# Causal multi-head attention with relative position bias, then a feed-forward block

A Trainium2 kernel in raw Bass, and a series of changes to it. Each change is traced through the code, then its result is given.

The kernel runs eight groups of four heads, two batches of 1024 tokens, as separate instruction streams on PE, ACT, DVE, Pool and the sync queue, ordered only by counted semaphores. For each group, 39 "units" on PE write raw scores or transposes into the `SM` banks of PSUM, and DVE reduces them to row maxima, which the sync queue moves into extra rows of `QA`. In twelve steps per group PE then forms scores in `ST`, ACT exponentiates them into `PT`, and PE accumulates values and denominators in `OV`, which ACT copies to `OT`. The sync queue gathers `OT` into `NUM` and `DEN`, and a tail of tasks, part of it threaded into the last group, does normalisation, output projection, residual and feed-forward. Banks are reused between phases, so each new writer awaits a count that shows the previous reader is done.

## The inputs

The reference program's inputs, by name, type and shape:

~~~text
L0_attn_x: float32 [2, 1024, 128]
L0_attn_Wq: float32 [128, 128]
L0_attn_bq: float32 [128]
L0_attn_Wk: float32 [128, 128]
L0_attn_bk: float32 [128]
L0_attn_Wv: float32 [128, 128]
L0_attn_bv: float32 [128]
L0_attn_Wo: float32 [128, 128]
L0_attn_bo: float32 [128]
L0_attn_rel_emb: float32 [32, 16]
L0_ffn_router_w: float32 [8, 128]
L0_ffn_router_b: float32 [8]
L0_ffn_w1: float32 [8, 128, 512]
L0_ffn_b1: float32 [8, 512]
L0_ffn_w2: float32 [8, 512, 128]
L0_ffn_b2: float32 [8, 128]
L0_ffn_gamma: float32 [128]
L0_ffn_beta: float32 [128]
~~~

## The kernel

This version passes the check below. Parts that the changes do not touch are left out, as marked.

~~~python
from contextlib import ExitStack
import numpy as np
import concourse.bass as bass
from concourse import mybir
F32 = mybir.dt.float32
BF16 = mybir.dt.bfloat16
FP16 = mybir.dt.float16
ALU = mybir.AluOpType
ACT = mybir.ActivationFunctionType
AX = mybir.AxisListType
B, N, D, H, HD = 2, 1024, 128, 16, 8
F = 512
NBUCKET, MAXDIST = 32, 128
SCALE = float(HD) ** -0.5
EPS = 1e-5
TILES = B * N // 128
TPB = N // 128
HG = 4
GPB = H // HG
G = B * GPB
NPART = 3
ROWS = NPART * NPART * HD
KS = 96
MROW = 96
KST = MROW + 2
IC = 512
NEG = -1.0e30
BSC = 64.0
LSC = 2048.0
MASK16 = -60000.0
BW = 384
NEARU = 240
STEPS = [(ic, jb) for ic in range(N // IC) for jb in range(4 * (ic + 1))]
NSTEP = len(STEPS)
FIRST_STEP = {ic: STEPS.index((ic, 0)) for ic in range(N // IC)}
def step_cols(ic, jb):
    off = max(0, jb * 128 - ic * IC)
    return off, IC - off
def s_units():
    out = []
    for ib in range(TPB):
        if ib >= 2:
            w = (ib - 1) * 128
            pieces = [(0, min(w, 512), 0)] + ([(512, w - 512, 1)] if w > 512 else [])
            for j0, pw, piece in pieces:
                nh = min(HG, 512 // pw)
                for h0 in range(0, HG, nh):
                    out.append(("far", ib, list(range(h0, h0 + nh)), j0, pw, piece))
        nh = HG if ib == 0 else 2
        for h0 in range(0, HG, nh):
            out.append(("near", ib, list(range(h0, h0 + nh))))
        if ib == 3:
            split0 = len(out) - 1
    out.insert(split0 + 4, ("m", 0))
    out.append(("m", 1))
    return out, split0
UNITS, SPLIT0 = s_units()
NU = len(UNITS)
NSM = 3
SPLIT = {SPLIT0: 0, NU - 2: 1}
assert NU % NSM == 0
NEAR0, NEAR1 = 176, 240
def near_cols(ic, jb):
    i0 = ic * IC + step_cols(ic, jb)[0]
    out = []
    for c, n in enumerate((NEAR0, NEAR1)):
        end = min(jb * 128 + n, (ic + 1) * IC)
        if end > i0:
            out.append((c, i0 - jb * 128 + 64 - 64 * c, end - i0))
    return out
def unit_cost(u):
    if u[0] == "m":
        return 200
    if u[0] == "far":
        return len(u[2]) * u[4] + 60
    return len(u[2]) * ((128 if u[1] == 0 else 256) + 75)
# ... lines 77 to 95 left out
NEXT_UNITS, OWN_UNITS = places()
RECIP_AFTER = (6, 14, 22, 30)
OWN0 = 22
def places0():
    own, out = {}, {}
    slots = [(s, pos) for s in range(FIRST_STEP[1] - 1) for pos in range(3)]
    for u in range(OWN0, NU - 1):
        own.setdefault(slots[(u - OWN0) * len(slots) // (NU - 1 - OWN0)], []).append(u)
    own[slots[-1]].append(NU - 1)
    out[slots[-1]] = list(range(FIRST0))
    slots = [(s, pos) for s in range(FIRST_STEP[1] - 1, NSTEP) for pos in range(3)]
    for u in range(FIRST0, NEXT0):
        out.setdefault(slots[(u - FIRST0) * len(slots) // (NEXT0 - FIRST0)], []).append(u)
    return out, own
# ... lines 110 to 112 left out
WITHIN = [("y", 0), ("t", 0), ("h0", 0), ("y", 1), ("h1", 0), ("t", 1), ("h2", 0), ("h3", 0),
          ("h0", 1), ("h1", 1)]
WITHIN_AT = {1: 0, 4: 1, 5: 2, 6: 4, 8: 5, 9: 6, 10: 8, 11: 9}
AFTER = [("y", 2), ("o", 0), ("h2", 1), ("h3", 1), ("t", 2), ("o", 1), ("h0", 2), ("h1", 2), ("h2", 2),
# ... lines 117 to 119 left out
LAST_BANK = BANKS2[-1]
assert LAST_BANK == 1
def tasks_at(s):
    if s not in WITHIN_AT:
        return range(0)
    later = [v for k, v in WITHIN_AT.items() if k > s]
    return range(WITHIN_AT[s], min(later) if later else len(WITHIN))
def last_on_bank(n):
    return next((m for m in range(n - 1, -1, -1) if BANKS2[m] == BANKS2[n]), None)
def wait_apart(eng, semaphore, value):
    if not isinstance(value, int):
        value = eng.to_reg(value)
        eng.wait_ge(semaphore, 1)
    eng.wait_ge(semaphore, value)
def build(nc, x, early, late, vectors, table, out):
    ctx = ExitStack()
    with ctx:
        def sb(name, shape, dt=F32):
            return ctx.enter_context(nc.sbuf_tensor(name, shape, dt))
        def sem(name):
            return ctx.enter_context(nc.semaphore(name))
        X = sb("X", [128, TILES, D])
        XN = sb("XN", [128, TILES, D])
        xnT = sb("xnT", [128, B, N])
        QS = sb("QS", [128, B, 2, NPART, N], BF16)
        QA = sb("QA", [128, 2, 2, HG, IC], BF16)
        KA = sb("KA", [128, 2, 2, HG, IC], BF16)
        TT = sb("TT", [128, 2, HG, NEARU], FP16)
        NB = sb("NB", [128, 2, HG, 256], BF16)
        NBH = sb("NBH", [128, H, 256], BF16)
        VA = sb("VA", [128, G, TPB, HG * HD])
        VG = sb("VG", [128, 2, TPB, HG, 2 * HD])
        PT = sb("PT", [128, 3, HG, IC])
        OT = sb("OT", [128, G, N])
        FM = sb("FM", [128, TPB, HG, 3])
        NM = sb("NM", [128, 2, 16])
        NMR = sb("NMR", [128, 2, 16])
        MC = sb("MC", [128, 2, 4, 2, HG], BF16)
        mrow = sb("mrow", [8, 2, IC], BF16)
        junk = sb("junk", [128, NSM, HG, 256], BF16)
        idb = sb("idb", [128, 128], BF16)
        flb = sb("flb", [128, 64 + 128], BF16)
        warm = sb("warm", [128, 1])
        tmp4 = sb("tmp4", [128, TILES])
        early_s = sb("early_s", [128, 5 * D + 64 + 8])
        wq_s, wk_s, wv_s, idf = (early_s[:, i * D:(i + 1) * D] for i in range(4))
# ... lines 166 to 182 left out
        U = sb("U", [128, 2, IC])
        Z = sb("Z", [128, 2, IC])
# ... lines 185 to 189 left out
        tT = work[:, 10 * IC:12 * IC].rearrange("p (c n) -> p c n", c=2)
        hid = [work[:, 0:4 * IC],
               KA[:, 0:1, :, :, :].rearrange("p o c h n -> p (o c h n)").bitcast(F32)]
        R = PT[:, 1:3, :, :]
        rev = PT[:, 0, :, :].rearrange("p h n -> p (h n)").bitcast(BF16).rearrange("p (h c) -> p h c", c=256)
        NUM, DEN = XN, xnT
        ps = ctx.enter_context(nc.psum_tensor("ps", [128, 8, 512], F32))
        ST = ps[:, 0:4, :].rearrange("p (b h) n -> p b h n", b=2)
        SM = ps[:, 4:4 + NSM, :]
        OV = ps[:, 7, :]
        qk_d = nc.dram_tensor("qk_scratch", (2, 2, NPART * G, HG * HD, IC), BF16, kind="Internal")
        f16_d = nc.dram_tensor("f16_scratch", (H, 2, BW), FP16, kind="Internal")
        fr_d = nc.dram_tensor("fr_scratch", (H, BW), BF16, kind="Internal")
        s_x = [sem(f"s_x{b}") for b in range(B)]
        s_w = sem("s_w")
        s_zero = sem("s_zero")
# ... lines 206 to 243 left out
        NW = 3
        block = ctx.enter_context(nc.Block())
        @block.sync
        def _(sp):
# ... lines 248 to 255 left out
            GN = HG * HD * IC
            QN, CN = 2 * NPART * G * GN, NPART * G * GN
            def store_q(b, c):
                sp.wait_ge(s_q3[b], c * 2 + 1)
                sp.dma_start(bass.AP(qk_d, c * CN + b * GPB * GN, [[IC, 128], [G * GN, NPART], [1, IC]]),
                             QS[:, b, 0, :, c * IC:(c + 1) * IC]).then_inc(s_qst[b][c], 16)
            def store_k(b, c):
                sp.wait_ge(s_q3[b], c * 2 + 2)
                for a in range(NPART):
                    sp.dma_start(bass.AP(qk_d, QN + c * CN + (b * GPB * NPART + a) * GN,
                                         [[NPART * GN, GPB], [IC, HG * HD], [1, IC]]),
                                 QS[:, b, 1, a, c * IC:(c + 1) * IC]).then_inc(s_qst[b][c], 16)
            def load_half(g, p, c):
                rows_q = [[0, NPART], [HG * IC, HD], [1, HG * IC]]
                rows_k = [[0, NPART], [HG * IC, NPART * HD], [1, HG * IC]]
                for a in range(NPART):
                    sp.dma_start(QA[24 * a:24 * a + 24, p, c, :, :].rearrange("r h n -> r (h n)"),
                                 bass.AP(qk_d, g * GN + (c * CN + a * G * GN), rows_q)).then_inc(s_ldqk[p][c], 16)
                sp.dma_start(KA[0:ROWS, p, c, :, :].rearrange("r h n -> r (h n)"),
                             bass.AP(qk_d, g * (NPART * GN) + (QN + c * CN), rows_k)).then_inc(s_ldqk[p][c], 16)
            def load_tt(hg, p):
                for part in range(2):
                    sp.dma_start(TT[64 * part:64 * part + 64, p, :, :],
                                 bass.AP(f16_d, hg * (HG * 2 * BW) + part * BW, [[1, 64], [2 * BW, HG], [1, NEARU]])
                                 ).then_inc(s_ldt[p], 16)
            def move_m(p, half, g):
                wait_apart(sp, s_smf, NU * g + (NU - 1 if half else UNITS.index(("m", 0))) + NSM + 1)
                for part in range(2):
                    sp.dma_start(QA[MROW + part:MROW + part + 1, p, half, :, :],
                                 mrow[4 * part:4 * part + 4, half, :]).then_inc(s_md[half], 16)
            def gather(g, c0, c1, done):
                b, hg = g // GPB, g % GPB
                num = NUM[:, b * TPB:(b + 1) * TPB, :].rearrange("p t d -> p (t d)")
                for h in range(HG):
                    r0 = 32 * hg + HD * h
                    sp.dma_start(DEN[r0:r0 + HD, b, c0:c1], OT[32 * h + HD:32 * h + 2 * HD, g, c0:c1]).then_inc(done, 16)
                for h in range(HG):
                    r0 = 32 * hg + HD * h
                    sp.dma_start(num[r0:r0 + HD, c0:c1], OT[32 * h:32 * h + HD, g, c0:c1]).then_inc(done, 16)
            store_q(0, 0)
            sp.wait_ge(s_f, 1)
# ... lines 297 to 320 left out
            def gather_all(g):
                sp.wait_ge(s_ov, 2 + 2 * (g + 1))
                gather(g, 0, N, s_g[g // GPB])
            def load(g, hg, p, sums=()):
# ... lines 325 to 327 left out
                move_m(1 - p, 0, g + 1)
                sp.wait_ge(s_str, 2 * NSTEP * g + 2 * (FIRST_STEP[1] + 4))
                load_half(g + 2, p, 0)
                for k in sums[1:]:
# ... lines 332 to 346 left out
            for c in range(2):
                sp.wait_ge(s_ov, 2 + 2 * (G - 1) + c + 1)
                gather(G - 1, c * IC, (c + 1) * IC, s_g[2 + c])
            ov = out.rearrange("b (t p) d -> p (b t) d", p=128)
# ... lines 351 to 357 left out
        def _(pool):
# ... lines 359 to 363 left out
            pool.wait_ge(s_zero, 3)
            nc.gpsimd.memset(VG[:, :, :, :, :], 1.0).then_inc(s_zero, 1)
            nc.gpsimd.memset(junk[:, :, :, :], 0.0).then_inc(s_zero, 1)
            nc.gpsimd.memset(mhalf[:, :], -0.5).then_inc(s_p2, 1)
            def copy_v(g, p):
                nc.gpsimd.tensor_copy(VG[:, p, :, :, 0:HD],
                                      VA[:, bass.ds(g, 1), :, :].rearrange("p o t (h d) -> p (o t) h d", d=HD)
                                      ).then_inc(s_vg, 1)
            def copy_nb(hg, p):
                nc.gpsimd.tensor_copy(NB[:, p, :, :], NBH[:, bass.ds(HG * hg, HG), :]).then_inc(s_nb, 1)
            pool.wait_ge(s_zero, 5)
            pool.wait_ge(s_v, TPB)
            copy_v(0, 0)
            copy_v(1, 1)
            for k in range(4):
                c, qk = k // 2, k % 2
                q = QS[:, 1, qk, :, c * IC:(c + 1) * IC]
                pool.wait_ge(s_r, k + 1)
                nc.gpsimd.tensor_copy(q[:, 1, :], R[:, 1, k, :]).then_inc(s_p0, 1)
                pool.wait_ge(s_p0, k + 1)
                nc.gpsimd.tensor_tensor(q[:, 2, :], R[:, 1, k, :], q[:, 1, :], ALU.subtract).then_inc(s_q3[1], 1)
            for done in s_nbh:
                pool.wait_ge(done, 4)
            copy_nb(1, 1)
            pool.wait_ge(s_w, 16 * NW)
# ... lines 389 to 399 left out
            def own(ins):
                np2[0] += 1
                ins.then_inc(s_p2, 1)
                pool.wait_ge(s_p2, np2[0])
            def rstd(c, dst, ready, done, n):
                pool.wait_ge(ready, n)
                v = tmp4[:, 4 * c:4 * c + 4]
                own(nc.gpsimd.tensor_scalar(v, mv[:, 4 * c:4 * c + 4, 1], EPS, None, ALU.add))
                nc.gpsimd.tensor_tensor(dst[:, 4 * c:4 * c + 4], v, mhalf[:, :], ALU.pow).then_inc(done, 1)
            def add_rows(c):
                pool.wait_ge(e_pe["t"], c + 1)
                t = T2[c].rearrange("p (t d) -> p t d", d=D)
                nc.gpsimd.tensor_tensor(t, t, rows[:, 4:5, :].broadcast_to([128, 4, D]), ALU.add).then_inc(e_tb, 1)
                x1 = X1[:, 4 * c:4 * c + 4, :]
                nc.gpsimd.tensor_tensor(x1, x1, rows[:, 3:4, :].broadcast_to([128, 4, D]), ALU.add).then_inc(e_xb, 1)
# ... lines 415 to 428 left out
        def _(act):
            act.wait_ge(s_w, 16 * NW)
            nc.scalar.activation(warm[:, :], cols[:, 3:4], ACT.Sqrt).then_inc(s_warm, 1)
            def turned(b):
                for half in range(2):
                    act.wait_ge(s_tp, TASK["T", b, half] + 1)
                    nc.scalar.copy(xnT[:, b, half * IC:(half + 1) * IC], ps[:, BANK["T", b, half], :]).then_inc(s_xt, 1)
            def first_parts(b):
                for c in range(2):
                    for qk in range(2):
                        act.wait_ge(s_tp, TASK["QK"[qk], b, c] + 1)
                        nc.scalar.activation(QS[:, b, qk, 0, c * IC:(c + 1) * IC], ps[:, BANK["QK"[qk], b, c], :],
                                             ACT.Identity, bias=cols[:, qk:qk + 1]).then_inc(s_q1, 1)
            def deviation(b):
                act.wait_ge(s_var, b + 1)
                nc.scalar.activation(sd[:, b * TPB:(b + 1) * TPB], mv[:, b * TPB:(b + 1) * TPB, 1], ACT.Sqrt,
                                     bias=cols[:, 3:4]).then_inc(s_sd, 1)
# ... lines 446 to 449 left out
            for i in range(0, 8, 2):
                act.wait_ge(s_flip, i + 1)
                nc.scalar.copy(NBH[:, 2 * i:2 * i + 2, :],
                               ps[:, 6, :].rearrange("p (h c) -> p h c", c=256)).then_inc(s_nbh[0], 1)
            turned(1)
            first_parts(1)
            act.wait_ge(s_warm, 1)
            nc.scalar.activation(warm[:, :], cols[:, 3:4], ACT.Exp).then_inc(s_warm, 1)
            def exps(g, s):
                off, w = step_cols(*STEPS[s])
                for q in range(2):
                    act.wait_ge(s_str, 2 * NSTEP * g + 2 * s + q + 1)
                    if q == 0:
                        act.wait_ge(s_pv, NSTEP * g + s + 1)
                    nc.scalar.activation(PT[:, s % 3, 2 * q:2 * q + 2, off:off + w],
                                         ST[:, q, :, off:off + w], ACT.Exp).then_inc(s_exp, 1)
            def sums(g, ic):
                act.wait_ge(s_pv, NSTEP * g + 3 + (NSTEP if ic else FIRST_STEP[1]))
                nc.scalar.copy(OT[:, bass.ds(g, 1), ic * IC:(ic + 1) * IC].rearrange("p o n -> p (o n)"),
                               OV[:, :]).then_inc(s_ov, 1)
            def group(g, last=False):
                for s in range(NSTEP):
                    if s + 1 < NSTEP:
                        exps(g, s + 1)
                    elif not last:
                        exps(g + 1, 0)
                    if s == FIRST_STEP[1] - 1:
                        sums(g, 0)
                    if last:
                        for n in tasks_at(s):
                            task(n)
                sums(g, 1)
            def task(n):
                kind, c = TASKS2[n]
                bank = ps[:, BANKS2[n], :]
                if kind == "t":
                    act.wait_ge(e_pe["t"], c + 1)
                    nc.scalar.copy(tT[:, c % 2, :], bank).then_inc(e_tTs, 1)
                elif kind[0] == "h":
                    f = int(kind[1])
                    act.wait_ge(e_pe["h"], h_count(n))
                    nc.scalar.activation(hid[c % 2][:, f * IC:(f + 1) * IC], bank, ACT.Relu,
                                         bias=cols[:, 4 + f:5 + f]).then_inc(e_hs, 1)
            act.wait_ge(s_q3[1], 4)
            exps(0, 0)
# ... lines 495 to 502 left out
        def _(dve):
            n0 = [0]
            def own(ins):
                n0[0] += 1
                ins.then_inc(s_d0, 1)
                dve.wait_ge(s_d0, n0[0])
            nc.vector.memset(OV[:, :], 0.0).then_inc(s_ov, 2)
            nc.vector.memset(FM[:, :, :, :], NEG).then_inc(s_smf, NSM)
            nc.vector.memset(st6[:, :, :], 0.0).then_inc(s_exp, 2)
            dve.wait_ge(s_exp, 2)
            def stats0(b):
                t0, t1 = b * TPB, (b + 1) * TPB
                dve.wait_ge(s_x[b], 16)
                for t in range(t0, t1):
                    last = nc.vector.bn_stats(st6[:, t, :], X[:, t, :])
                own(last)
                for t in range(t0, t1):
                    last = nc.vector.bn_aggr(mv[:, t, :], st6[:, t, :])
                last.then_inc(s_var, 1)
            def norm(b):
                t0, t1 = b * TPB, (b + 1) * TPB
                dve.wait_ge(s_sd, b + 1)
                own(nc.vector.reciprocal(rs[:, t0:t1], sd[:, t0:t1]))
                for t in range(t0, t1):
                    last = nc.vector.tensor_scalar(XN[:, t, :], X[:, t, :], mv[:, t, 0:1], rs[:, t:t + 1],
                                                   ALU.subtract, ALU.mult)
                    if t % 4 == 3:
                        last.then_inc(s_xn, 1)
            def split(b, c, qk):
                k = b * 4 + c * 2 + qk
                dve.wait_ge(s_q1, k + 1)
                bank = ps[:, BANK["QK"[qk], b, c], :]
                q = QS[:, b, qk, :, c * IC:(c + 1) * IC]
                R_ = R[:, 0, k, :]
                own(nc.vector.scalar_tensor_tensor(R_, bank, cols[:, qk:qk + 1], q[:, 0, :],
                                                   ALU.add, ALU.subtract))
                own(nc.vector.tensor_copy(q[:, 1, :], R_))
                nc.vector.tensor_tensor(q[:, 2, :], R_, q[:, 1, :], ALU.subtract).then_inc(s_q3[0], 1)
            def remainder(c, qk):
                k = 2 * c + qk
                dve.wait_ge(s_q1, 4 + k + 1)
                nc.vector.scalar_tensor_tensor(R[:, 1, k, :], ps[:, BANK["QK"[qk], 1, c], :], cols[:, qk:qk + 1],
                                               QS[:, 1, qk, 0, c * IC:(c + 1) * IC],
                                               ALU.add, ALU.subtract).then_inc(s_r, 1)
            def copy_v(b, half):
                dve.wait_ge(s_tp, TASK["V", b, half] + 1)
                for i in range(4):
                    jb = 4 * half + i
                    nc.vector.tensor_tensor(VA[:, b * GPB:(b + 1) * GPB, jb, :],
                                            ps[:, BANK["V", b, half], i * 128:(i + 1) * 128]
                                            .rearrange("p (g r) -> p g r", g=GPB),
                                            rows[:, 0, :].rearrange("p (g r) -> p g r", g=GPB), ALU.add).then_inc(s_v, 1)
            stats0(0)
            norm(0)
# ... lines 557 to 562 left out
            nc.vector.scalar_tensor_tensor(Fr[:, :], ps[0:H, BANK["F", 0, 1], 0:BW], SCALE,
                                           mk_s[:, 1, :], ALU.mult, ALU.add).then_inc(s_f, 1)
            split(0, 0, 1)
            own(nc.vector.scalar_tensor_tensor(Ff[:, :], ps[0:H, BANK["F", 0, 0], 0:BW], SCALE / BSC,
                                               mk_s[:, 0, :], ALU.mult, ALU.add))
            own(nc.vector.tensor_copy(F16[:, 0, :], Ff[:, :]))
            own(nc.vector.tensor_tensor(Ff[:, :], Ff[:, :], F16[:, 0, :], ALU.subtract))
            nc.vector.tensor_scalar(F16[:, 1, :], Ff[:, :], LSC, None, ALU.mult).then_inc(s_f, 1)
            for qk in range(2):
                split(0, 1, qk)
            norm(1)
            for i in range(1, 8, 2):
                dve.wait_ge(s_flip, i + 1)
                nc.vector.tensor_copy(NBH[:, 2 * i:2 * i + 2, :],
                                      ps[:, 7, :].rearrange("p (h c) -> p h c", c=256)).then_inc(s_nbh[1], 1)
            for half in range(2):
                copy_v(0, half)
            dve.wait_ge(s_zero, 5)
            def unit(g, p, k, direct=False):
                u = UNITS[k]
                bank = SM[:, k % NSM, :]
                wait_apart(dve, s_smr, NU * g + k + 1)
                if u[0] == "m":
                    half = u[1]
                    nc.vector.tensor_copy(mrow[:, half, :], bank.bitcast(BF16)[0:8, 0:IC]).then_inc(s_smf, 1)
                    return
                ib, heads = u[1], u[2]
                if u[0] == "far":
                    w, piece = u[4], u[5]
                    nc.vector.tensor_reduce(FM[:, ib, heads[0]:heads[-1] + 1, piece],
                                            bank[:, 0:w * len(heads)].rearrange("p (h n) -> p h n", n=w),
                                            AX.X, ALU.max).then_inc(s_smf, 1)
                else:
                    w = 128 if ib == 0 else 256
                    nb = NBH if direct else NB[:, p, :, :]
                    for i, h in enumerate(heads):
                        last = nc.vector.tensor_tensor_reduce(junk[:, k % NSM, i, 0:w], bank[:, i * w:(i + 1) * w],
                                                              nb[:, h, 256 - w:256], 1.0, NEG, ALU.add, ALU.max,
                                                              FM[:, ib, h, 2:3])
                    last.then_inc(s_smf, 1)
                if k in SPLIT:
                    half = SPLIT[k]
                    dve.wait_ge(s_smf, NU * g + k + NSM + 1)
                    fm = FM[:, 4 * half:4 * half + 4, :, :].rearrange("p i h q -> p (i h) q")
                    nm, nr = NM[:, half, :], NMR[:, half, :]
                    m0, m1 = (MC[:, half, :, q, :] for q in range(2))
                    v = 4 * g + 2 * half
                    nc.vector.tensor_reduce(nm, fm, AX.X, ALU.max, negate=True).then_inc(s_dm, 1)
                    dve.wait_ge(s_dm, v + 1)
                    nm3 = nm.rearrange("p (i h) -> p i h", h=HG)
                    nr3 = nr.rearrange("p (i h) -> p i h", h=HG)
                    nc.vector.tensor_copy(m0, nm3).then_inc(s_dm, 1)
                    dve.wait_ge(s_dm, v + 2)
                    nc.vector.tensor_tensor(m1, nm3, m0, ALU.subtract).then_inc(s_ms, 1)
            def units(g, p, with_reciprocals=False):
                dve.wait_ge(s_nb, g)
                for k in range(NU - 1):
                    unit(g, p, k)
                    if with_reciprocals and k in RECIP_AFTER:
                        i = RECIP_AFTER.index(k)
                        if i == 0:
                            dve.wait_ge(s_g[0], 128 * GPB)
                        den = DEN[:, 0, 128 * i:128 * i + 128]
                        nc.vector.reciprocal(den, den).then_inc(s_rc, 1)
            dve.wait_ge(s_nbh[0], 4)
            dve.wait_ge(s_nbh[1], 4)
            for k in range(NU - 1):
                if k in (5, 9):
# ... lines 631 to 636 left out
            with dve.Fori(0, G // 2 - 1) as r:
                for p in range(2):
                    g = 2 * r + p
                    unit(g, p, NU - 1)
                    units(g + 1, 1 - p)
            unit(G - 2, 0, NU - 1)
            units(G - 1, 1, with_reciprocals=True)
            unit(G - 1, 1, NU - 1)
            n2 = [0]
            def own2(ins):
                n2[0] += 1
                ins.then_inc(s_d2, 1)
                dve.wait_ge(s_d2, n2[0])
            def normalise(c):
                b, o = c // 2, (c % 2) * IC
                num = NUM[:, 4 * c:4 * c + 4, :].rearrange("p t d -> p (t d)")
                den = DEN[:, b, o:o + IC]
                if c == 0:
                    dve.wait_ge(s_rc, len(RECIP_AFTER))
                else:
                    if b == 1:
                        dve.wait_ge(s_g[1], 128 * (GPB - 1))
                        dve.wait_ge(s_g[c], 128)
                    own2(nc.vector.reciprocal(den, den))
                nc.vector.tensor_tensor(num, num, den, ALU.mult).then_inc(e_at, 1)
            def stats(src, c, done):
                for i in range(4):
                    last = nc.vector.bn_stats(st6[:, 4 * c + i, :], src(i))
                own2(last)
                for t in range(4 * c, 4 * c + 4):
                    last = nc.vector.bn_aggr(mv[:, t, :], st6[:, t, :])
                last.then_inc(done, 1)
            def residual(c):
                dve.wait_ge(e_pe["y"], c + 1)
                nc.vector.tensor_tensor(X1[:, 4 * c:4 * c + 4, :].rearrange("p t d -> p (t d)"),
                                        ps[:, BANKS2[TASKS2.index(("y", c))], :],
                                        X[:, 4 * c:4 * c + 4, :].rearrange("p t d -> p (t d)"), ALU.add).then_inc(e_x1, 1)
                dve.wait_ge(e_x1, c + 1)
                stats(lambda i: X1[:, 4 * c + i, :], c, e_v2)
            def norm2(c):
                dve.wait_ge(e_r2, c + 1)
                for i in range(4):
                    t = 4 * c + i
                    last = nc.vector.tensor_scalar(T2[c][:, i * 128:(i + 1) * 128], X1[:, t, :], mv[:, t, 0:1],
                                                   sd[:, t:t + 1], ALU.subtract, ALU.mult)
                last.then_inc(e_t, 1)
            def ffn_sum(c):
                got = (ps[:, LAST_BANK:LAST_BANK + 4, 0:128] if c == 3 else
                       ps[:, BANKS2[TASKS2.index(("o", c))], :].rearrange("p (t d) -> p t d", d=D))
                dve.wait_ge(e_pe["o"], c + 1)
                dve.wait_ge(e_tb, c + 1)
                nc.vector.tensor_tensor(Z[:, c % 2, :].rearrange("p (t d) -> p t d", d=D), got,
                                        T2[c].rearrange("p (t d) -> p t d", d=D),
                                        ALU.add).then_inc(e_z, 1)
                dve.wait_ge(e_z, c + 1)
                stats(lambda i: Z[:, c % 2, i * 128:(i + 1) * 128], c, e_v3)
            def scaled(c):
                dve.wait_ge(e_v3, c + 1)
                if c >= 2:
                    dve.wait_ge(e_out[c % 2], 16)
                for i in range(4):
                    z, u = (a[:, c % 2, i * 128:(i + 1) * 128] for a in (Z, U))
                    last = nc.vector.scalar_tensor_tensor(u, z, mv[:, 4 * c + i, 0:1], rows[:, 2, :],
                                                          ALU.subtract, ALU.mult)
                last.then_inc(e_sc, 1)
            def finish(c):
                dve.wait_ge(e_sc, c + 1)
                dve.wait_ge(e_r3, c + 1)
                dve.wait_ge(e_xb, c + 1)
                for i in range(4):
                    t, u = 4 * c + i, U[:, c % 2, i * 128:(i + 1) * 128]
                    last = nc.vector.scalar_tensor_tensor(u, u, rs[:, t:t + 1], X1[:, t, :], ALU.mult, ALU.add)
                last.then_inc(e_u, 1)
            dve.wait_ge(s_xb, TILES)
            normalise(0)
            residual(0)
            normalise(1)
            norm2(0)
            residual(1)
            norm2(1)
            normalise(2)
            residual(2)
            norm2(2)
            ffn_sum(0)
            scaled(0)
            normalise(3)
            ffn_sum(1)
            residual(3)
            norm2(3)
            finish(0)
            scaled(1)
            finish(1)
# ... lines 729 to 735 left out
        def _(pe):
            def task_f(i):
                nc.tensor.matmul(ps[0:H, BANK["F", 0, i], 0:BW], emb_s[:, :], oh_s[:, i, :],
                                 start=True, stop=True).then_inc(s_tp, 1)
            def task_t(b, half):
                pe.wait_ge(s_xn, 2 * b + half + 1)
                for i in range(4):
                    last = nc.tensor.transpose(ps[:, BANK["T", b, half], i * 128:(i + 1) * 128],
                                               XN[:, b * TPB + 4 * half + i, :], idf[:, :])
                last.then_inc(s_tp, 1)
            def task_qk(b, c, qk):
                pe.wait_ge(s_xt, 2 * b + c + 1)
                nc.tensor.matmul(ps[:, BANK["QK"[qk], b, c], :], (wq_s, wk_s)[qk][:, :],
                                 xnT[:, b, c * IC:(c + 1) * IC], start=True, stop=True).then_inc(s_tp, 1)
            def task_v(b, half):
                for i in range(4):
                    j0 = (4 * half + i) * 128
                    last = nc.tensor.matmul(ps[:, BANK["V", b, half], i * 128:(i + 1) * 128],
                                            xnT[:, b, j0:j0 + 128], wv_s[:, :], start=True, stop=True)
                last.then_inc(s_tp, 1)
            def task_qks(b, c):
                for qk in range(2):
                    task_qk(b, c, qk)
# ... lines 759 to 768 left out
            pe.wait_ge(s_f, 2)
            pe.wait_ge(s_ov, 2)
            pe.wait_ge(s_cst, 2)
            for i in range(8):
                if i >= 2:
                    pe.wait_ge(s_nbh[i % 2], i // 2)
                nc.tensor.matmul(ps[:, 6 + i % 2, :], flb[:, 64:192], rev[:, 2 * i:2 * i + 2, :],
                                 start=True, stop=True).then_inc(s_flip, 1)
            pe.wait_ge(s_q3[0], 2)
            task_t(1, 0)
            task_t(1, 1)
            def unit(g, p, k):
                u = UNITS[k]
                bank = SM[:, k % NSM, :]
                pe.wait_ge(s_smf, NU * g + k + 1)
                if u[0] == "m":
                    half = u[1]
                    pe.wait_ge(s_ms, 2 * g + half + 1)
                    for i in range(4):
                        last = nc.tensor.transpose(bank.bitcast(BF16)[0:8, i * 128:(i + 1) * 128],
                                                   MC[:, half, i, :, :].rearrange("p q h -> p (q h)"), idb[:, :])
                    last.then_inc(s_smr, 1)
                    return
                ib, heads = u[1], u[2]
                if u[0] == "far":
                    j0, w = u[3], u[4]
                else:
                    j0, w = max(0, ib - 1) * 128, 128 if ib == 0 else 256
                cuts = [(j0, w)] if j0 // IC == (j0 + w - 1) // IC else [(j0, IC - j0), (IC, j0 + w - IC)]
                for i, h in enumerate(heads):
                    for j, n in cuts:
                        last = nc.tensor.matmul(bank[:, i * w + j - j0:i * w + j - j0 + n],
                                                QA[0:KS, p, ib // 4, h, (ib % 4) * 128:(ib % 4 + 1) * 128],
                                                KA[0:KS, p, j // IC, h, j % IC:j % IC + n], start=True, stop=True)
                last.then_inc(s_smr, 1)
            def scores(g, p, s, q):
# ... lines 805 to 807 left out
                if q == 0 and jb == 0:
                    pe.wait_ge(s_md[ic], 32 * g + 32)
                pe.wait_ge(s_exp, 2 * NSTEP * g + 2 * s + q + 1)
                for h in range(2 * q, 2 * q + 2):
# ... lines 812 to 815 left out
                for h in range(2 * q, 2 * q + 2):
                    for c, u0, n in near:
                        last = nc.tensor.matmul(ST[64 * c:64 * c + 64, q, h % 2, off:off + n], flb[:, 0:64],
                                                TT[:, p, h, u0:u0 + n], start=False, stop=True,
                                                skip_group_check=True)
                last.then_inc(s_str, 1)
            def values(g, p, s):
                ic, jb = STEPS[s]
                off, w = step_cols(ic, jb)
                if jb == 0:
                    pe.wait_ge(s_ov, 2 * g + ic + 2)
                pe.wait_ge(s_exp, 2 * NSTEP * g + 2 * s + 4)
                for h in range(HG):
                    last = nc.tensor.matmul(OV[32 * h:32 * h + 2 * HD, off:off + w], VG[:, p, jb, h, :],
                                            PT[:, s % 3, h, off:off + w], start=(jb == 0),
                                            stop=(jb == 4 * ic + 3), skip_group_check=True)
                last.then_inc(s_pv, 1)
            def task(n):
                kind, c = TASKS2[n]
                bank = ps[:, BANKS2[n], :]
                if n == 0:
                    pe.wait_ge(s_late, 16)
                    pe.wait_ge(s_smf, NSM + NU * G)
                if BANKS2[n] >= 6 and n < len(WITHIN) + 8:
                    pe.wait_ge(s_ov, 2 + 2 * G)
                m = last_on_bank(n)
                if m is not None:
                    k, cm = TASKS2[m]
                    if k[0] == "h":
                        pe.wait_ge(e_hs, h_count(m))
                    else:
                        pe.wait_ge({"y": e_x1, "t": e_tTs, "o": e_z}[k], cm + 1)
                if kind == "y":
                    pe.wait_ge(e_at, c + 1)
                    for i in range(4):
                        last = nc.tensor.matmul(bank[:, i * 128:(i + 1) * 128], NUM[:, 4 * c + i, :], wo_s[:, :],
                                                start=True, stop=True)
                elif kind == "t":
                    pe.wait_ge(e_t, c + 1)
                    for i in range(4):
                        last = nc.tensor.transpose(bank[:, i * 128:(i + 1) * 128], T2[c][:, i * 128:(i + 1) * 128], idf[:, :])
                elif kind[0] == "h":
                    f = int(kind[1])
                    pe.wait_ge(e_tTs, c + 1)
                    last = nc.tensor.matmul(bank, w1_s[:, f * 128:(f + 1) * 128], tT[:, c % 2, :], start=True, stop=True)
                else:
                    def tile_of(i):
                        return ps[:, LAST_BANK + i, 0:128] if c == 3 else bank[:, i * 128:(i + 1) * 128]
                    if c == 3:
                        for ready, count in ((e_x1, 4), (e_z, 3), (e_tTs, 4)):
                            pe.wait_ge(ready, count)
                    order = ([(f, i) for f in range(4) for i in range(4)] if c == 3 else
                             [(f, i) for i in range(4) for f in range(4)])
                    for k, (f, i) in enumerate(order):
                        if k < 4 or (c == 3 and i == 0):
                            pe.wait_ge(e_hs, h_count(TASKS2.index((f"h{f}", c))))
                        last = nc.tensor.matmul(tile_of(i), hid[c % 2][:, f * IC + i * 128:f * IC + (i + 1) * 128],
                                                w2_s[:, f, :], start=(f == 0), stop=(f == 3), skip_group_check=True)
                last.then_inc(e_pe[kind[0]], 1)
            def group(g, p, load, last=False, first=False):
                def s_units_at(s, pos):
                    for k in (OWN_UNITS0 if first else OWN_UNITS).get((s, pos), []):
                        unit(g, p, k)
                    if not last:
                        for k in (NEXT_UNITS0 if first else NEXT_UNITS).get((s, pos), []):
                            if k in HALF_UNITS:
                                pe.wait_ge(s_ldqk[1 - p][HALF_UNITS[k]], 64 * load)
                            unit(g + 1, 1 - p, k)
                for s in range(NSTEP):
                    if s + 1 < NSTEP:
                        at = (g, p, s + 1)
                    else:
                        at = None if last else (g + 1, 1 - p, 0)
                        if not last:
                            pe.wait_ge(s_ldt[1 - p], 32 * load)
                    if at:
                        scores(*at, 0)
                    s_units_at(s, 0)
                    if at:
                        scores(*at, 1)
                    s_units_at(s, 1)
                    if s == 0:
                        pe.wait_ge(s_vg, g + 1)
                    values(g, p, s)
                    s_units_at(s, 2)
                    if last:
                        for n in tasks_at(s):
                            task(n)
            HALF_UNITS = {0: 0, min(k for k, u in enumerate(UNITS) if u[0] != "m" and u[1] >= 4): 1}
            pe.wait_ge(s_q3[0], 4)
            pe.wait_ge(s_nbh[0], 4)
            pe.wait_ge(s_nbh[1], 4)
            for k in range(OWN0):
                if k == 2:
                    pe.wait_ge(s_v, TPB)
                    task_qks(1, 0)
                if k == 6:
                    task_qks(1, 1)
                if k == 10:
                    pe.wait_ge(s_r, 2)
                    task_v(1, 0)
                    task_v(1, 1)
                if k in HALF_UNITS:
                    pe.wait_ge(s_ldqk[0][HALF_UNITS[k]], 64)
                unit(0, 0, k)
            pe.wait_ge(s_r, 4)
            pe.wait_ge(s_v, 2 * TPB)
            nc.tensor.matmul(ps[0:64, 0, 0:64], flb[:, 0:64], flb[:, 0:64], start=True, stop=True).then_inc(s_pv, 3)
            pe.wait_ge(s_ldt[0], 32)
            scores(0, 0, 0, 0)
# ... lines 926 to 933 left out
            for n in range(len(WITHIN), len(TASKS2)):
                if n == len(WITHIN):
                    pe.wait_ge(s_exp, 2 + 2 * NSTEP * G)
                task(n)
def h_count(n):
    return sum(k[0] == "h" for k, _ in TASKS2[:n + 1])
def stage0_tasks():
    order = []
    for b in range(B):
        order += [("T", b, 0), ("T", b, 1), ("Q", b, 0), ("K", b, 0)]
        if b == 0:
            order += [("F", 0, 0), ("F", 0, 1)]
        order += [("Q", b, 1), ("K", b, 1), ("V", b, 0), ("V", b, 1)]
    bank = {("F", 0, 0): 6, ("F", 0, 1): 7}
    bank.update({("T", 0, 0): 0, ("T", 0, 1): 1, ("Q", 0, 0): 2, ("K", 0, 0): 3, ("Q", 0, 1): 4,
                 ("K", 0, 1): 5, ("V", 0, 0): 0, ("V", 0, 1): 1,
                 ("T", 1, 0): 2, ("T", 1, 1): 3, ("Q", 1, 0): 0, ("K", 1, 0): 1, ("Q", 1, 1): 2,
                 ("K", 1, 1): 3, ("V", 1, 0): 0, ("V", 1, 1): 1})
    return {t: n for n, t in enumerate(order)}, bank
TASK, BANK = stage0_tasks()
def _bucket(n):
    n = np.asarray(n)
    exact = NBUCKET // 2
    large = exact + (np.log(np.maximum(n, 1).astype(np.float32) / np.float32(exact))
                     / np.float32(np.log(MAXDIST / exact)) * np.float32(NBUCKET - exact)).astype(np.int32)
    return np.where(n < exact, np.maximum(n, 0), np.minimum(large, NBUCKET - 1))
def _constants():
    n = np.arange(BW) - 127
# ... lines 962 to 979 left out
def kernel(L0_attn_x, L0_attn_Wq, L0_attn_bq, L0_attn_Wk, L0_attn_bk, L0_attn_Wv, L0_attn_bv, L0_attn_Wo,
# ... lines 981 to 1005 left out
    for k, a in arrays.items():
        ins[k] = nc.dram_tensor("in_" + k, a.shape, _mybir.dt.from_np(a.dtype), kind="ExternalInput").ap()
        feed["in_" + k] = a
    out = nc.dram_tensor("out_0", (B, N, D), F32, kind="ExternalOutput").ap()
# ... lines 1010 to 1013 left out
~~~

## The check

Each version is built for the chip and then run in the instruction-level simulator with its race detector on. The run must end, and the outputs must be finite and agree with the reference within bounds. A version can fail by a data race (a PSUM bank conflict among them), a semaphore race, a deadlock, NaN or inf, wrong values, a read of memory that it has not written, or a refusal by the build. The simulator fills memory that was never written with NaN and refuses most reads of bytes that still belong to an earlier tile.

## Change 1, to the kernel above

~~~diff
--- before.py
+++ after.py
@@ -835,7 +835,7 @@
                 bank = ps[:, BANKS2[n], :]
                 if n == 0:
                     pe.wait_ge(s_late, 16)
-                    pe.wait_ge(s_smf, NSM + NU * G)
+                    pe.wait_ge(s_smf, 2 + NU * G)
                 if BANKS2[n] >= 6 and n < len(WITHIN) + 8:
                     pe.wait_ge(s_ov, 2 + 2 * G)
                 m = last_on_bank(n)
@@ -903,8 +903,6 @@
                             task(n)
             HALF_UNITS = {0: 0, min(k for k, u in enumerate(UNITS) if u[0] != "m" and u[1] >= 4): 1}
             pe.wait_ge(s_q3[0], 4)
-            pe.wait_ge(s_nbh[0], 4)
-            pe.wait_ge(s_nbh[1], 4)
             for k in range(OWN0):
                 if k == 2:
                     pe.wait_ge(s_v, TPB)
~~~

The change lowers the `s_smf` count that `task` awaits on PE at `n == 0` from `NSM + NU * G` to `2 + NU * G`, and removes PE's two `s_nbh` waits before its first units. Two things are to be checked: whether every flip result in bank 6 is copied to `NBH` before `unit` overwrites it, and whether the last unit's bank is read before any `task` writes it.

Flip `i = 6` is the last in bank 6, and ACT copies it; PE's flip loop awaits `s_nbh[0]` only up to 3. `SM` is banks 4 to 6, so `k = 2` is the first unit on bank 6. Ahead of it PE runs `task_qks(1, 0)`, whose `pe.wait_ge(s_xt, 2 * b + c + 1)` asks for 3. `turned(0)` gives 2; the third comes from `turned(1)`, which ACT issues behind all four copies, and the Trainium skill's PSUM page calls ScalarE's queue strict FIFO. Bank 6 is read by then. Bank 7 is read too: the `pe.wait_ge(s_v, TPB)` ahead of `task_qks(1, 0)` counts DVE's `copy_v`, which DVE issues behind its four flip copies. DVE keeps its own `s_nbh` waits before it uses `NBH`.

`s_smf` starts at 3 and gains 39 × 8 = 312, so 314 leaves only the last unit unread: `k = 38`, bank 4 + 38 % 3 = 6. Task 0 runs at `s = 1`. On bank 6 or above it would await `s_ov` 18, which needs `values` steps PE has yet to issue, so its bank lies below 6. Later tasks start at `s = 4`, after `scores` for step 4 awaited `s_md[1]` 256; that takes all eight `move_m` calls of half 1, the last behind `s_smf` 315.

Verdict: it passes the check.

Result: the version passed the check.

## Change 2, on top of change 1

~~~diff
--- before.py
+++ after.py
@@ -56,9 +56,8 @@
     return out, split0
 UNITS, SPLIT0 = s_units()
 NU = len(UNITS)
-NSM = 3
 SPLIT = {SPLIT0: 0, NU - 2: 1}
-assert NU % NSM == 0
+assert NU % 2 == 1
 NEAR0, NEAR1 = 176, 240
 def near_cols(ic, jb):
     i0 = ic * IC + step_cols(ic, jb)[0]
@@ -156,7 +155,7 @@
         NMR = sb("NMR", [128, 2, 16])
         MC = sb("MC", [128, 2, 4, 2, HG], BF16)
         mrow = sb("mrow", [8, 2, IC], BF16)
-        junk = sb("junk", [128, NSM, HG, 256], BF16)
+        junk = sb("junk", [128, 2, HG, 256], BF16)
         idb = sb("idb", [128, 128], BF16)
         flb = sb("flb", [128, 64 + 128], BF16)
         warm = sb("warm", [128, 1])
@@ -195,8 +194,8 @@
         NUM, DEN = XN, xnT
         ps = ctx.enter_context(nc.psum_tensor("ps", [128, 8, 512], F32))
         ST = ps[:, 0:4, :].rearrange("p (b h) n -> p b h n", b=2)
-        SM = ps[:, 4:4 + NSM, :]
-        OV = ps[:, 7, :]
+        SM = ps[:, 4:6, :]
+        OV = ps[:, 6:8, :]
         qk_d = nc.dram_tensor("qk_scratch", (2, 2, NPART * G, HG * HD, IC), BF16, kind="Internal")
         f16_d = nc.dram_tensor("f16_scratch", (H, 2, BW), FP16, kind="Internal")
         fr_d = nc.dram_tensor("fr_scratch", (H, BW), BF16, kind="Internal")
@@ -279,7 +278,7 @@
                                  bass.AP(f16_d, hg * (HG * 2 * BW) + part * BW, [[1, 64], [2 * BW, HG], [1, NEARU]])
                                  ).then_inc(s_ldt[p], 16)
             def move_m(p, half, g):
-                wait_apart(sp, s_smf, NU * g + (NU - 1 if half else UNITS.index(("m", 0))) + NSM + 1)
+                wait_apart(sp, s_smf, NU * g + (NU - 1 if half else UNITS.index(("m", 0))) + 3)
                 for part in range(2):
                     sp.dma_start(QA[MROW + part:MROW + part + 1, p, half, :, :],
                                  mrow[4 * part:4 * part + 4, half, :]).then_inc(s_md[half], 16)
@@ -466,14 +465,14 @@
             def sums(g, ic):
                 act.wait_ge(s_pv, NSTEP * g + 3 + (NSTEP if ic else FIRST_STEP[1]))
                 nc.scalar.copy(OT[:, bass.ds(g, 1), ic * IC:(ic + 1) * IC].rearrange("p o n -> p (o n)"),
-                               OV[:, :]).then_inc(s_ov, 1)
+                               OV[:, ic, :]).then_inc(s_ov, 1)
             def group(g, last=False):
                 for s in range(NSTEP):
                     if s + 1 < NSTEP:
                         exps(g, s + 1)
                     elif not last:
                         exps(g + 1, 0)
-                    if s == FIRST_STEP[1] - 1:
+                    if s == FIRST_STEP[1] + 1:
                         sums(g, 0)
                     if last:
                         for n in tasks_at(s):
@@ -506,8 +505,9 @@
                 n0[0] += 1
                 ins.then_inc(s_d0, 1)
                 dve.wait_ge(s_d0, n0[0])
-            nc.vector.memset(OV[:, :], 0.0).then_inc(s_ov, 2)
-            nc.vector.memset(FM[:, :, :, :], NEG).then_inc(s_smf, NSM)
+            nc.vector.memset(OV[:, 0, :], 0.0).then_inc(s_ov, 1)
+            nc.vector.memset(OV[:, 1, :], 0.0).then_inc(s_ov, 1)
+            nc.vector.memset(FM[:, :, :, :], NEG).then_inc(s_smf, 2)
             nc.vector.memset(st6[:, :, :], 0.0).then_inc(s_exp, 2)
             dve.wait_ge(s_exp, 2)
             def stats0(b):
@@ -580,7 +580,7 @@
             dve.wait_ge(s_zero, 5)
             def unit(g, p, k, direct=False):
                 u = UNITS[k]
-                bank = SM[:, k % NSM, :]
+                bank = SM[:, (p + k) % 2, :]
                 wait_apart(dve, s_smr, NU * g + k + 1)
                 if u[0] == "m":
                     half = u[1]
@@ -596,13 +596,13 @@
                     w = 128 if ib == 0 else 256
                     nb = NBH if direct else NB[:, p, :, :]
                     for i, h in enumerate(heads):
-                        last = nc.vector.tensor_tensor_reduce(junk[:, k % NSM, i, 0:w], bank[:, i * w:(i + 1) * w],
+                        last = nc.vector.tensor_tensor_reduce(junk[:, (p + k) % 2, i, 0:w], bank[:, i * w:(i + 1) * w],
                                                               nb[:, h, 256 - w:256], 1.0, NEG, ALU.add, ALU.max,
                                                               FM[:, ib, h, 2:3])
                     last.then_inc(s_smf, 1)
                 if k in SPLIT:
                     half = SPLIT[k]
-                    dve.wait_ge(s_smf, NU * g + k + NSM + 1)
+                    dve.wait_ge(s_smf, NU * g + k + 3)
                     fm = FM[:, 4 * half:4 * half + 4, :, :].rearrange("p i h q -> p (i h) q")
                     nm, nr = NM[:, half, :], NMR[:, half, :]
                     m0, m1 = (MC[:, half, :, q, :] for q in range(2))
@@ -779,7 +779,7 @@
             task_t(1, 1)
             def unit(g, p, k):
                 u = UNITS[k]
-                bank = SM[:, k % NSM, :]
+                bank = SM[:, (p + k) % 2, :]
                 pe.wait_ge(s_smf, NU * g + k + 1)
                 if u[0] == "m":
                     half = u[1]
@@ -823,10 +823,10 @@
                 ic, jb = STEPS[s]
                 off, w = step_cols(ic, jb)
                 if jb == 0:
-                    pe.wait_ge(s_ov, 2 * g + ic + 2)
+                    pe.wait_ge(s_ov, 2 * g + ic + 1)
                 pe.wait_ge(s_exp, 2 * NSTEP * g + 2 * s + 4)
                 for h in range(HG):
-                    last = nc.tensor.matmul(OV[32 * h:32 * h + 2 * HD, off:off + w], VG[:, p, jb, h, :],
+                    last = nc.tensor.matmul(OV[32 * h:32 * h + 2 * HD, ic, off:off + w], VG[:, p, jb, h, :],
                                             PT[:, s % 3, h, off:off + w], start=(jb == 0),
                                             stop=(jb == 4 * ic + 3), skip_group_check=True)
                 last.then_inc(s_pv, 1)
~~~

The change gives `SM` two banks instead of three, gives `OV` one bank per `ic`, adjusts the `s_smf` and `s_ov` counts, and moves `sums(g, 0)` two steps later. Two things are to be checked: whether `(p + k) % 2` and the `s_smf` counts keep each `SM` bank unwritten until read, and whether `values` starts on an `OV` bank only after `sums` has copied it.

Unit `k` of group `g` is number 39g + k overall. Since 39 is odd and `p` is the parity of `g`, `(p + k) % 2` alternates without a break across groups. `s_smf` begins at 2 and gains 1 per unit read, so PE's `pe.wait_ge(s_smf, NU * g + k + 1)` means 39g + k − 1 units read: all through the unit two back, which held the same bank. The waits with `+ 3` count 2 plus the units through `k` itself, and `2 + NU * G` counts all 312.

Two memsets bring `s_ov` to 2, and each `sums` adds 1 in the order (0,0), (0,1), (1,0). A wait for `2 * g + ic + 1` therefore means 2g + ic − 1 copies, the last being `sums(g - 1, ic)`, the former use of that bank. `sums(g, 0)` awaits `s_pv` 12g + 7, the end of step 3, and steps 4 on write the other bank. `exps(g, 6)`, now ahead of it, awaits the same 12g + 7, and of the `sums` copies `values` at step 4 needs none after `sums(g - 1, 1)`, so no circle forms.

Verdict: it passes the check.

Result: the version passed the check.

## Change 3, on top of change 2

~~~diff
--- before.py
+++ after.py
@@ -681,12 +681,9 @@
                                                    sd[:, t:t + 1], ALU.subtract, ALU.mult)
                 last.then_inc(e_t, 1)
             def ffn_sum(c):
-                got = (ps[:, LAST_BANK:LAST_BANK + 4, 0:128] if c == 3 else
-                       ps[:, BANKS2[TASKS2.index(("o", c))], :].rearrange("p (t d) -> p t d", d=D))
                 dve.wait_ge(e_pe["o"], c + 1)
                 dve.wait_ge(e_tb, c + 1)
-                nc.vector.tensor_tensor(Z[:, c % 2, :].rearrange("p (t d) -> p t d", d=D), got,
-                                        T2[c].rearrange("p (t d) -> p t d", d=D),
+                nc.vector.tensor_tensor(Z[:, c % 2, :], ps[:, BANKS2[TASKS2.index(("o", c))], :], T2[c],
                                         ALU.add).then_inc(e_z, 1)
                 dve.wait_ge(e_z, c + 1)
                 stats(lambda i: Z[:, c % 2, i * 128:(i + 1) * 128], c, e_v3)
@@ -910,7 +907,8 @@
                 if k == 6:
                     task_qks(1, 1)
                 if k == 10:
-                    pe.wait_ge(s_r, 2)
+                    for done in s_nbh:
+                        pe.wait_ge(done, 4)
                     task_v(1, 0)
                     task_v(1, 1)
                 if k in HALF_UNITS:
@@ -946,7 +944,7 @@
     bank.update({("T", 0, 0): 0, ("T", 0, 1): 1, ("Q", 0, 0): 2, ("K", 0, 0): 3, ("Q", 0, 1): 4,
                  ("K", 0, 1): 5, ("V", 0, 0): 0, ("V", 0, 1): 1,
                  ("T", 1, 0): 2, ("T", 1, 1): 3, ("Q", 1, 0): 0, ("K", 1, 0): 1, ("Q", 1, 1): 2,
-                 ("K", 1, 1): 3, ("V", 1, 0): 0, ("V", 1, 1): 1})
+                 ("K", 1, 1): 3, ("V", 1, 0): 6, ("V", 1, 1): 7})
     return {t: n for n, t in enumerate(order)}, bank
 TASK, BANK = stage0_tasks()
 def _bucket(n):
~~~

The change makes `ffn_sum` read one whole bank for every `c`, moves the second batch's V products to banks 6 and 7, and has PE await `s_nbh` instead of `s_r` there. Two things are to be checked: whether `ffn_sum(3)` reads the columns that PE's `task` writes, and whether banks 6 and 7 are free from the flip reads until `copy_v` has read them.

For `c == 3` PE's `tile_of(i)` returns `ps[:, LAST_BANK + i, 0:128]`, and `assert LAST_BANK == 1` puts the four row tiles in columns 0:128 of banks 1, 2, 3 and 4. `ffn_sum(3)` now reads `ps[:, BANKS2[TASKS2.index(("o", c))], :]`, the 512 columns of one bank, and pairs columns 128i to 128i + 127 with row tile `i`. No matmul of that task writes columns 128:512 of any bank. They hold what earlier matmuls left, since a `start` matmul clears written-bits over the bank but not data, as the Trainium skill's PSUM page states.

The wait on `e_pe["o"]` orders the read after the matmuls; it does not change the place. At most tile 0 is right. Tiles 1 to 3, rows 640 to 1023 of batch 1, get finite foreign sums in `Z`, and their statistics follow.

At the other place, four copies on each `s_nbh` entry precede `task_v`, and `pe.wait_ge(s_v, 2 * TPB)` covers all 16 reads of `copy_v` before any `values`. It holds; the output of the last chunk is wrong.

Verdict: it gives wrong values.

Result: the version gave wrong values.

~~~text
output 0 (2, 1024, 128): relative error 1.311e-01 (under 2e-2 is asked for); farthest at (1, 917, 15): -3.1891872882843018 for -0.0719839334487915
~~~

## Change 4, on top of change 2

~~~diff
--- before.py
+++ after.py
@@ -910,7 +910,8 @@
                 if k == 6:
                     task_qks(1, 1)
                 if k == 10:
-                    pe.wait_ge(s_r, 2)
+                    for done in s_nbh:
+                        pe.wait_ge(done, 4)
                     task_v(1, 0)
                     task_v(1, 1)
                 if k in HALF_UNITS:
@@ -946,7 +947,7 @@
     bank.update({("T", 0, 0): 0, ("T", 0, 1): 1, ("Q", 0, 0): 2, ("K", 0, 0): 3, ("Q", 0, 1): 4,
                  ("K", 0, 1): 5, ("V", 0, 0): 0, ("V", 0, 1): 1,
                  ("T", 1, 0): 2, ("T", 1, 1): 3, ("Q", 1, 0): 0, ("K", 1, 0): 1, ("Q", 1, 1): 2,
-                 ("K", 1, 1): 3, ("V", 1, 0): 0, ("V", 1, 1): 1})
+                 ("K", 1, 1): 3, ("V", 1, 0): 6, ("V", 1, 1): 7})
     return {t: n for n, t in enumerate(order)}, bank
 TASK, BANK = stage0_tasks()
 def _bucket(n):
~~~

The change moves the second batch's V products from banks 0 and 1 to banks 6 and 7, and has PE await both `s_nbh` semaphores instead of `s_r` before them. Two things are to be checked: whether the flip results in banks 6 and 7 are read before `task_v` writes there, and whether `copy_v(1, half)` has read those banks before `values` writes `OV`.

Even flips lie in bank 6 and ACT copies them; odd flips lie in bank 7 and DVE copies them. Each side raises its `s_nbh` entry four times, and PE awaits 4 on both at `k == 10`, so both banks are read before `task_v(1, 0)`. The wait cannot hang: PE has passed unit 9, whose `s_smf` 10 means 8 units read, and DVE awaits both counts before its first unit. Units use banks 4 and 5 only. The dropped `s_r` wait guarded banks 0 and 1, whose next writers, `nc.tensor.matmul(ps[0:64, 0, 0:64]` and the `scores` after it, stand behind `pe.wait_ge(s_r, 4)`.

`copy_v` takes its bank from the same `BANK` table and adds 4 to `s_v` per half, 16 over two batches. PE's `pe.wait_ge(s_v, 2 * TPB)` asks for all 16 before `scores(0, 0, 0, 0)`, hence before any `values`. The first `values` matmul on each bank has `start=True` and covers columns 0:512, so V residue is overwritten. Rows past `2 * HD` in a quadrant keep some; `gather` reads only rows 32h to 32h + 15.

Verdict: it passes the check.

Result: the version passed the check.

## Change 5, to the kernel above

~~~diff
--- before.py
+++ after.py
@@ -647,18 +647,19 @@
                 n2[0] += 1
                 ins.then_inc(s_d2, 1)
                 dve.wait_ge(s_d2, n2[0])
+            def invert(c, part, parts):
+                w = IC // parts
+                if c >= 2:
+                    dve.wait_ge(s_g[1], 128 * (GPB - 1))
+                    dve.wait_ge(s_g[c], 128)
+                den = DEN[:, c // 2, (c % 2) * IC + part * w:(c % 2) * IC + (part + 1) * w]
+                own2(nc.vector.reciprocal(den, den))
             def normalise(c):
-                b, o = c // 2, (c % 2) * IC
-                num = NUM[:, 4 * c:4 * c + 4, :].rearrange("p t d -> p (t d)")
-                den = DEN[:, b, o:o + IC]
                 if c == 0:
                     dve.wait_ge(s_rc, len(RECIP_AFTER))
-                else:
-                    if b == 1:
-                        dve.wait_ge(s_g[1], 128 * (GPB - 1))
-                        dve.wait_ge(s_g[c], 128)
-                    own2(nc.vector.reciprocal(den, den))
-                nc.vector.tensor_tensor(num, num, den, ALU.mult).then_inc(e_at, 1)
+                num = NUM[:, 4 * c:4 * c + 4, :].rearrange("p t d -> p (t d)")
+                nc.vector.tensor_tensor(num, num, DEN[:, c // 2, (c % 2) * IC:(c % 2 + 1) * IC],
+                                        ALU.mult).then_inc(e_at, 1)
             def stats(src, c, done):
                 for i in range(4):
                     last = nc.vector.bn_stats(st6[:, 4 * c + i, :], src(i))
@@ -710,15 +711,19 @@
             dve.wait_ge(s_xb, TILES)
             normalise(0)
             residual(0)
+            invert(1, 0, 2)
+            norm2(0)
+            invert(1, 1, 2)
             normalise(1)
-            norm2(0)
             residual(1)
             norm2(1)
+            invert(2, 0, 1)
             normalise(2)
             residual(2)
             norm2(2)
             ffn_sum(0)
             scaled(0)
+            invert(3, 0, 1)
             normalise(3)
             ffn_sum(1)
             residual(3)
~~~

The change moves the reciprocals out of `normalise` into `invert`, computes those for `c = 1` in two halves, and places `norm2(0)` between the halves, ahead of `normalise(1)`. Two things are to be checked: whether every `DEN` column that `normalise` reads is gathered and inverted exactly once beforehand, and whether the new DVE order leaves no circular wait with the order of `TASKS2` on PE and ACT.

Columns 0:512 of `DEN[:, 0]` are inverted in four blocks of 128 by `RECIP_AFTER`, behind `s_g[0]` 512, and `normalise(0)` awaits `s_rc` 4. That 512 counts four groups gathered over all `N` columns, so it covers `c = 1` too. `invert(1, 0, 2)` takes 512:768 and `invert(1, 1, 2)` takes 768:1024, both ahead of `normalise(1)`. For `c` of 2 and 3, `invert` keeps the waits on `s_g[1]` 384 and `s_g[c]` 128, and takes each half of batch 1 once. `own2` awaits each reciprocal's completion before the multiply.

In `WITHIN`, ("t", 0) stands before ("y", 1). `normalise(1)` raises `e_at` to 2, which PE awaits at ("y", 1), and PE reaches that after ("t", 0), which awaits `norm2(0)`. So `norm2(0)` can go first: it needs `e_r2` 1, following from `residual(0)`. The second `invert` and `normalise(1)` then await nothing foreign. ACT's tasks before `sums(7, 1)` concern chunks 0 and 1, whose `norm2` both precede `invert(2, 0, 1)` on DVE. The waits on `s_g[2]` and `s_g[3]` keep their positions, so no circle arises.

Verdict: it passes the check.

Result: the version passed the check.
